# A change to a kernel

A Trainium2 kernel in Tile. Each change is traced through the code before it is run; then its result is given, and at the end why.

## The reference

~~~python
import numpy as np
import jax
import jax.numpy as jnp
def _softmax(x, axis=-1):
    return jax.nn.softmax(x, axis=axis)
def _gelu(x):
    return jax.nn.gelu(x, approximate=True)
def _silu(x):
    return jax.nn.silu(x)
def _sigmoid(x):
    return jax.nn.sigmoid(x)
def _layernorm(x, axis=-1, eps=1e-05):
    m = jnp.mean(x, axis=axis, keepdims=True)
    v = jnp.var(x, axis=axis, keepdims=True)
    return (x - m) / jnp.sqrt(v + eps)
def _scatter_add(tgt, idx, src, axis=0):
    return tgt.at[idx].add(src)
def _segment_sum(src, seg, n):
    return jax.ops.segment_sum(src, seg, n)
kernel_name = 'mk_macaron_d1_jaxref_r8_a52be8'
def setup_inputs(seed: int=0):
    np.random.seed(seed)
    _w = jnp.asarray
    def _L0_attn_setup():
        import jax, jax.numpy as jnp
        import numpy as np
        E = 256
        H = 3
        key = jax.random.key(seed)
        ks = jax.random.split(key, 6)
        B, N = (4, 256)
        x = jax.random.normal(ks[0], (B, N, E), dtype=jnp.float32)
        Wq = jax.random.normal(ks[1], (H, E, E), dtype=jnp.float32) * 0.02
        Wk = jax.random.normal(ks[2], (H, E, E), dtype=jnp.float32) * 0.02
        Wv = jax.random.normal(ks[3], (H, E, E), dtype=jnp.float32) * 0.02
        fc_w = jax.random.normal(ks[4], (E, E), dtype=jnp.float32) * 0.02
        fc_b = jax.random.normal(ks[5], (E,), dtype=jnp.float32) * 0.02
        return {'x': x, 'Wq': Wq, 'Wk': Wk, 'Wv': Wv, 'fc_w': fc_w, 'fc_b': fc_b}
    _L0_attn_in = _L0_attn_setup()
    def _L0_ffn_setup():
        import jax, jax.numpy as jnp
        import numpy as np
        B, S, H = (1, 128, 256)
        F = 128
        E = 16
        K = 2
        NS = 1
        ROUTE_SCALE = 1.0
        key = jax.random.key(seed)
        ks = jax.random.split(key, 8)
        def w(k, shape, fan_in):
            return jax.random.normal(k, shape, jnp.float32) * fan_in ** (-0.5)
        return {'hidden_states': jax.random.normal(ks[0], (B, S, H), jnp.float32), 'gate_w': w(ks[1], (H, E), H), 'expert_bias': jnp.zeros((E,), jnp.float32), 'shared_gate_w': w(ks[2], (H, F * NS), H), 'shared_up_w': w(ks[3], (H, F * NS), H), 'shared_down_w': w(ks[4], (F * NS, H), F * NS), 'experts_gate_up': w(ks[5], (E, H, 2 * F), H), 'experts_down': w(ks[6], (E, F, H), F)}
    _L0_ffn_in = _L0_ffn_setup()
    _d = {'L0_attn_x': _L0_attn_in['x'], 'L0_attn_Wq': _L0_attn_in['Wq'], 'L0_attn_Wk': _L0_attn_in['Wk'], 'L0_attn_Wv': _L0_attn_in['Wv'], 'L0_attn_fc_w': _L0_attn_in['fc_w'], 'L0_attn_fc_b': _L0_attn_in['fc_b'], 'L0_ffn_gate_w': _L0_ffn_in['gate_w'], 'L0_ffn_expert_bias': _L0_ffn_in['expert_bias'], 'L0_ffn_shared_gate_w': _L0_ffn_in['shared_gate_w'], 'L0_ffn_shared_up_w': _L0_ffn_in['shared_up_w'], 'L0_ffn_shared_down_w': _L0_ffn_in['shared_down_w'], 'L0_ffn_experts_gate_up': _L0_ffn_in['experts_gate_up'], 'L0_ffn_experts_down': _L0_ffn_in['experts_down']}
    _x0 = _d['L0_attn_x']
    _d['L0_attn_x'] = jax.random.normal(jax.random.fold_in(jax.random.key(seed), 1), (4, 512, 256), dtype=_x0.dtype)
    del _x0
    return _d
def reference(L0_attn_x, L0_attn_Wq, L0_attn_Wk, L0_attn_Wv, L0_attn_fc_w, L0_attn_fc_b, L0_ffn_gate_w, L0_ffn_expert_bias, L0_ffn_shared_gate_w, L0_ffn_shared_up_w, L0_ffn_shared_down_w, L0_ffn_experts_gate_up, L0_ffn_experts_down):
    def _L0_attn_ref(x, Wq, Wk, Wv, fc_w, fc_b):
        import jax, jax.numpy as jnp
        import numpy as np
        E = 256
        H = 3
        Q = jnp.einsum('bne,hde->hbnd', x, Wq)
        K = jnp.einsum('bne,hde->hbnd', x, Wk)
        V = jnp.einsum('bne,hde->hbnd', x, Wv)
        scale = 1.0 / jnp.sqrt(jnp.float32(E))
        scores = jnp.einsum('hbnd,hbmd->hbnm', Q, K) * scale
        w = jax.nn.softmax(scores, axis=2)
        attn = jnp.einsum('hbnm,hbmd->hbnd', w, V)
        mean = jnp.mean(attn, axis=0)
        return mean @ fc_w.T + fc_b
    def _L0_ffn_ref(hidden_states, gate_w, expert_bias, shared_gate_w, shared_up_w, shared_down_w, experts_gate_up, experts_down):
        import jax, jax.numpy as jnp
        import numpy as np
        B, S, H = (1, 128, 256)
        F = 128
        E = 16
        K = 2
        NS = 1
        ROUTE_SCALE = 1.0
        b, s, h = hidden_states.shape
        x = hidden_states.reshape(-1, h)
        T = x.shape[0]
        router_logits = (x @ gate_w).astype(jnp.float32)
        scores = jax.nn.sigmoid(router_logits)
        _, selected = jax.lax.top_k(scores + expert_bias[None, :], K)
        top_scores = jnp.take_along_axis(scores, selected, axis=1)
        top_scores = top_scores / (top_scores.sum(-1, keepdims=True) + 1e-20)
        top_scores = top_scores * ROUTE_SCALE
        shared = jax.nn.silu(x @ shared_gate_w) * (x @ shared_up_w) @ shared_down_w
        comb = jnp.zeros((T, E), jnp.float32).at[jnp.arange(T)[:, None], selected].add(top_scores)
        routed = jnp.zeros_like(x)
        for e in range(E):
            gu = x @ experts_gate_up[e]
            g, u = jnp.split(gu, 2, axis=-1)
            routed = routed + comb[:, e:e + 1] * (jax.nn.silu(g) * u @ experts_down[e])
        return (shared + routed).reshape(b, s, h)
    x = L0_attn_x
    x = x + 0.5 * _L0_ffn_ref(_layernorm(x, axis=-1), L0_ffn_gate_w, L0_ffn_expert_bias, L0_ffn_shared_gate_w, L0_ffn_shared_up_w, L0_ffn_shared_down_w, L0_ffn_experts_gate_up, L0_ffn_experts_down)
    x = x + _L0_attn_ref(_layernorm(x, axis=-1), L0_attn_Wq, L0_attn_Wk, L0_attn_Wv, L0_attn_fc_w, L0_attn_fc_b)
    x = x + 0.5 * _L0_ffn_ref(_layernorm(x, axis=-1), L0_ffn_gate_w, L0_ffn_expert_bias, L0_ffn_shared_gate_w, L0_ffn_shared_up_w, L0_ffn_shared_down_w, L0_ffn_experts_gate_up, L0_ffn_experts_down)
    return x
_drawn_inputs = setup_inputs
def setup_inputs(seed=0):
    import zlib
    import numpy as np
    out = dict(_drawn_inputs(seed))
    spreads = {'L0_ffn_expert_bias': (0.0, 0.1)}
    factors = {'L0_attn_Wq': 8.0,
     'L0_attn_Wk': 8.0,
     'L0_attn_Wv': 6.719,
     'L0_attn_fc_w': 7.094,
     'L0_attn_fc_b': 4.942}
    for name, (base, spread) in spreads.items():
        noise = np.random.default_rng([zlib.crc32(name.encode()), seed]).standard_normal(out[name].shape)
        drawn = base * np.exp(spread * noise) if base else spread * noise
        out[name] = jnp.asarray(drawn.astype(out[name].dtype))
    for name, factor in factors.items():
        out[name] = (out[name] * factor).astype(out[name].dtype)
    return out
~~~

## The kernel

This version passes the check below.

~~~python
from contextlib import ExitStack
import concourse.bass as bass
import concourse.tile as tile
from concourse import mybir
from concourse._compat import with_exitstack
from concourse.masks import make_identity
F32 = mybir.dt.float32
BF16 = mybir.dt.bfloat16
F16 = mybir.dt.float16
I32 = mybir.dt.int32
AF = mybir.ActivationFunctionType
ALU = mybir.AluOpType
AX = mybir.AxisListType
P = 128
@with_exitstack
def tile_macaron_block(
    ctx: ExitStack,
    tc: tile.TileContext,
    x: bass.AP,
    Wq: bass.AP,
    Wk: bass.AP,
    Wv: bass.AP,
    fc_w: bass.AP,
    fc_b: bass.AP,
    gate_w: bass.AP,
    expert_bias: bass.AP,
    shared_gate_w: bass.AP,
    shared_up_w: bass.AP,
    shared_down_w: bass.AP,
    experts_gate_up: bass.AP,
    experts_down: bass.AP,
    out: bass.AP,
):
    nc = tc.nc
    B, N, H = x.shape
    NH = Wq.shape[0]
    NE = gate_w.shape[1]
    F = shared_gate_w.shape[1]
    NJ = N // P
    NC = H // P
    NT = B * NJ
    NK = 2
    NS = (NK * NT * P + NE * (P - 1)) // P
    EPS = 1e-5
    BIG = 3.0e38
    MAGIC = 12582912.0
    CEIL = 0.5 - 1.0 / (2 * P)
    assert F == P and N == 512
    const = ctx.enter_context(tc.tile_pool(name="const", bufs=1))
    weights = ctx.enter_context(tc.tile_pool(name="weights", bufs=1))
    acts = ctx.enter_context(tc.tile_pool(name="acts", bufs=1))
    small = ctx.enter_context(tc.tile_pool(name="small", bufs=4))
    route = ctx.enter_context(tc.tile_pool(name="route", bufs=1))
    work = ctx.enter_context(tc.tile_pool(name="work", bufs=2))
    att = ctx.enter_context(tc.tile_pool(name="att", bufs=2))
    dram = ctx.enter_context(tc.tile_pool(name="dram", bufs=1, space=bass.MemoryType.DRAM))
    psum = ctx.enter_context(tc.tile_pool(name="psum", bufs=3, space=bass.MemoryType.PSUM))
    xs = []
    for b in range(B):
        xb = acts.tile([P, NJ, H], F32, tag=f"x{b}", name=f"x{b}")
        nc.sync.dma_start(out=xb, in_=x[b].rearrange("(p j) h -> p j h", j=NJ))
        xs.append(xb)
    def load_rows(dram, name, eng):
        t = weights.tile([P, NC, dram.shape[1]], F32, tag=name, name=name)
        eng.dma_start(out=t, in_=dram.rearrange("(c p) f -> p c f", p=P))
        return t
    wr = load_rows(gate_w, "wr", nc.scalar)
    bias_bc = const.tile([P, NE], F32, tag="bias_bc", name="bias_bc")
    nc.scalar.dma_start(out=bias_bc, in_=expert_bias.partition_broadcast(P))
    sg = load_rows(shared_gate_w, "sg", nc.scalar)
    su = load_rows(shared_up_w, "su", nc.scalar)
    sd = weights.tile([P, H], F32, tag="sd", name="sd")
    nc.scalar.dma_start(out=sd, in_=shared_down_w)
    fcb_bc = const.tile([P, H], F32, tag="fcb_bc", name="fcb_bc")
    nc.sync.dma_start(out=fcb_bc, in_=fc_b.partition_broadcast(P))
    fcw = load_rows(fc_w, "fcw", nc.sync)
    watts = []
    for h in range(NH):
        wh = att.tile([P, 3, NC, H], F32, tag="ex", name=f"w{h}", bufs=3)
        for i, w in enumerate((Wq, Wk, Wv)):
            nc.sync.dma_start(out=wh[:, i], in_=w[h].rearrange("(c p) f -> p c f", p=P))
        watts.append([wh[:, i] for i in range(3)])
    gu = weights.tile([P, NE, NC, 2 * F], F32, tag="gu", name="gu")
    dn = weights.tile([P, NE, H], F32, tag="dn", name="dn")
    for e in range(NE):
        nc.sync.dma_start(
            out=gu[:, e], in_=experts_gate_up[e].rearrange("(c p) f -> p c f", p=P)
        )
        nc.sync.dma_start(out=dn[:, e], in_=experts_down[e])
    ident = const.tile([P, P], F32, tag="ident", name="ident")
    make_identity(nc, ident)
    eps = const.tile([P, 1], F32, tag="eps", name="eps")
    nc.gpsimd.memset(eps, EPS)
    def iota(name, pattern, base, mult, dtype=F32):
        n = 1
        for _, k in pattern:
            n *= k
        t = const.tile([P, n], dtype, tag=name, name=name)
        nc.gpsimd.iota(
            t, pattern=pattern, base=base, channel_multiplier=mult,
            allow_small_or_imprecise_dtypes=True,
        )
        return t
    rev = iota("rev", [[-1, NE]], NE, 0)
    col = iota("col", [[1, P]], 0, 0)
    cols = iota("cols", [[1, NS]], 0, 0)
    tok = iota("tok", [[P, NT]], 0, 1)
    ones = const.tile([P, P], BF16, tag="ones", name="ones")
    nc.gpsimd.memset(ones, 1.0)
    one_e = const.tile([P, NE], F32, tag="one_e", name="one_e")
    nc.gpsimd.memset(one_e, 1.0)
    row = iota("row", [[0, 1]], 0, 1)
    before = const.tile([P, P], BF16, tag="before", name="before")
    nc.vector.tensor_scalar(before, col, row[:, 0:1], None, ALU.is_gt)
    def layernorm_T(b, which, keep=None):
        n = f"{which}_{b}"
        mv = small.tile([P, NJ, 2], F32, tag="mv", name=f"mv_{n}")
        for j in range(NJ):
            st = small.tile([P, 6], F32, tag="st", name=f"st_{n}_{j}")
            nc.vector.bn_stats(out=st, in_=xs[b][:, j, :])
            nc.vector.bn_aggr(out=mv[:, j, :], in_=st)
        std = small.tile([P, NJ], F32, tag="std", name=f"std_{n}")
        nc.scalar.activation(std, mv[:, :, 1], AF.Sqrt, bias=eps)
        rstd = small.tile([P, NJ], F32, tag="rstd", name=f"rstd_{n}")
        nc.vector.reciprocal(rstd, std)
        pts = [psum.tile([P, N], F32, tag="dn", name=f"pt_{n}_{c}") for c in range(NC)]
        xn = work.tile([P, NJ, H], F32, tag="xn", name=f"xn_{n}")
        for j in range(NJ):
            nc.vector.tensor_scalar(
                xn[:, j, :], xs[b][:, j, :], mv[:, j, 0:1], rstd[:, j : j + 1],
                ALU.subtract, ALU.mult,
            )
            for c in range(NC):
                nc.tensor.transpose(
                    pts[c][:, j * P : (j + 1) * P], xn[:, j, c * P : (c + 1) * P], ident
                )
        if keep is not None:
            nc.scalar.dma_start(
                out=keep[b * N : (b + 1) * N, :].rearrange("(j p) h -> p j h", p=P), in_=xn
            )
        xnT = acts.tile([P, NC, N], F32, tag=f"xnT{b}", name=f"xnT_{n}")
        nc.scalar.copy(xnT[:, 0, :], pts[0])
        nc.vector.tensor_copy(xnT[:, 1, :], pts[1])
        return xnT
    class Ffn:
        def __init__(self, which):
            self.w = which
            self.xn_d = dram.tile([NT * P, H], F32, tag=f"xn_d_{which}", name=f"xn_d_{which}")
            self.y_d = dram.tile([NS * P, H], F32, tag=f"y_d_{which}", name=f"y_d_{which}")
            self.xnT = {}
            self.psr = psum.tile([P, 512], F32, tag="rt", name=f"psr_{which}", bufs=1)
            self.one = route.tile([P, NK, NT, NE], F32, tag="one", name=f"one_{which}")
            self.fl = route.tile([P, NK, NT], F32, tag="fl", name=f"fl_{which}")
            self.rm = route.tile([P, NK, NT], F32, tag="rm", name=f"rm_{which}")
            self.wk = route.tile([P, NK, NT], F32, tag="wk", name=f"wk_{which}")
            self.m = route.tile([P, NT, NE], BF16, tag="m", name=f"m_{which}")
            self.cum = route.tile([P, NT + 1, NE], BF16, tag="cum", name=f"cum_{which}")
            self.hot = route.tile([P, NK, NT, P], F16, tag="hot", name=f"hot_{which}")
            nc.gpsimd.memset(self.cum[:, 0, :], 0.0)
        def router(self, b):
            w = self.w
            xnT = self.xnT[b] = layernorm_T(b, f"ln{w}", self.xn_d)
            ts = slice(b * NJ, (b + 1) * NJ)
            for j in range(NJ):
                t = b * NJ + j
                for c in range(NC):
                    nc.tensor.matmul(
                        self.psr[:, t * NE : (t + 1) * NE],
                        xnT[:, c, j * P : (j + 1) * P],
                        wr[:, c, :],
                        start=(c == 0),
                        stop=(c == NC - 1),
                    )
            def t3(name):
                return small.tile([P, NJ, NE], F32, tag=name, name=f"{name}_{w}_{b}", bufs=2)
            def tk(name):
                return small.tile([P, NK, NJ], F32, tag=name, name=f"{name}_{w}_{b}", bufs=2)
            def t2(name):
                return small.tile([P, NJ], F32, tag=name, name=f"{name}_{w}_{b}", bufs=2)
            def over_e(t):
                return t.unsqueeze(2).to_broadcast([P, NJ, NE])
            def over_t(t):
                return t.unsqueeze(1).to_broadcast([P, NJ, NE])
            def over_k(t):
                return t.unsqueeze(1).to_broadcast([P, NK, NJ, NE])
            s = t3("s")
            nc.scalar.activation(
                s,
                self.psr[:, b * NJ * NE : (b + 1) * NJ * NE].rearrange("p (t e) -> p t e", e=NE),
                AF.Sigmoid,
            )
            key = t3("key")
            nc.vector.tensor_tensor(key, s, over_t(bias_bc), ALU.add)
            for k in range(NK):
                top, first = t2(f"top{k}"), t2(f"first{k}")
                eq, one = t3(f"eq{k}"), self.one[:, k, ts, :]
                nc.vector.tensor_reduce(top, key, AX.X, ALU.max)
                nc.vector.tensor_tensor(eq, key, over_e(top), ALU.is_equal)
                nc.vector.tensor_tensor(eq, eq, over_t(rev), ALU.mult)
                nc.vector.tensor_reduce(first, eq, AX.X, ALU.max)
                nc.vector.tensor_tensor(one, over_t(rev), over_e(first), ALU.is_equal)
                if k == 0:
                    nc.vector.scalar_tensor_tensor(key, one, -BIG, key, ALU.mult, ALU.add)
            m = self.m[:, ts, :]
            nc.vector.tensor_tensor(m, self.one[:, 0, ts, :], self.one[:, 1, ts, :], ALU.add)
            for j in range(NJ):
                t = b * NJ + j
                nc.vector.tensor_tensor(
                    self.cum[:, t + 1, :], self.cum[:, t, :], self.m[:, t, :], ALU.add
                )
            rank = self.psk = psum.tile([P, 512], F32, tag="rk", name=f"psk_{w}_{b}", bufs=1)
            n = NJ * NE
            nc.tensor.matmul(rank[:, 0:n], before, m, start=True, stop=False)
            nc.tensor.matmul(rank[:, 0:n], ones, self.cum[:, ts, :], start=False, stop=True)
            if b == B - 1:
                nc.tensor.matmul(rank[:, n : n + NE], ones, self.cum[:, NT, :], start=True, stop=True)
            rank3 = rank[:, 0:n].rearrange("p (t e) -> p t e", e=NE)
            rk = small.tile([P, NK, NJ, NE], F32, tag="rk", name=f"rk_{w}_{b}", bufs=2)
            nc.vector.tensor_tensor(rk, self.one[:, :, ts, :], over_k(rank3), ALU.mult)
            r = tk("r")
            nc.vector.tensor_reduce(r, rk, AX.X, ALU.add)
            fl, rm = self.fl[:, :, ts], self.rm[:, :, ts]
            a, c = tk("a"), tk("c")
            nc.vector.tensor_scalar(a, r, 1.0 / P, -CEIL, ALU.mult, ALU.add)
            nc.vector.tensor_scalar(c, a, MAGIC, None, ALU.add)
            nc.vector.tensor_scalar(fl, c, -MAGIC, None, ALU.add)
            nc.vector.scalar_tensor_tensor(rm, fl, -float(P), r, ALU.mult, ALU.add)
            for k in range(NK):
                for j in range(NJ):
                    t = b * NJ + j
                    nc.vector.tensor_scalar(
                        self.hot[:, k, t, :], col, self.rm[:, k, t : t + 1], None, ALU.is_equal
                    )
            sk4 = small.tile([P, NK, NJ, NE], F32, tag="sk4", name=f"sk4_{w}_{b}", bufs=2)
            sk, den, rec = tk("sk"), t2("den"), t2("rec")
            nc.vector.tensor_tensor(sk4, self.one[:, :, ts, :], over_k(s), ALU.mult)
            nc.vector.tensor_reduce(sk, sk4, AX.X, ALU.add)
            nc.vector.tensor_tensor(den, sk[:, 0, :], sk[:, 1, :], ALU.add)
            nc.vector.tensor_scalar(den, den, 1e-20, None, ALU.add)
            nc.vector.reciprocal(rec, den)
            nc.vector.scalar_tensor_tensor(
                self.wk[:, :, ts], sk, 0.5,
                rec.unsqueeze(1).to_broadcast([P, NK, NJ]), ALU.mult, ALU.mult,
            )
        def table(self):
            w = self.w
            def te(name, dtype=F32):
                return route.tile([P, NE], dtype, tag=name, name=f"{name}_{w}")
            n = NJ * NE
            a, c, nt, incl, off = te("na"), te("nc"), te("nt"), te("incl"), te("off")
            nc.vector.tensor_scalar(a, self.psk[:, n : n + NE], 1.0 / P, CEIL, ALU.mult, ALU.add)
            nc.vector.tensor_scalar(c, a, MAGIC, None, ALU.add)
            nc.vector.tensor_scalar(nt, c, -MAGIC, None, ALU.add)
            nc.vector.tensor_tensor_scan(incl, one_e, nt, 0.0, ALU.mult, ALU.add)
            nc.vector.tensor_tensor(off, incl, nt, ALU.subtract)
            oq4 = route.tile([P, NK * NT, NE], F32, tag="oq4", name=f"oq4_{w}")
            q = route.tile([P, NK * NT], F32, tag="q", name=f"q_{w}")
            nc.vector.tensor_tensor(
                oq4, self.one.rearrange("p k t e -> p (k t) e"),
                off.unsqueeze(1).to_broadcast([P, NK * NT, NE]), ALU.mult,
            )
            nc.vector.tensor_reduce(q, oq4, AX.X, ALU.add)
            fl = self.fl.rearrange("p k t -> p (k t)")
            nc.vector.tensor_tensor(q, q, fl, ALU.add)
            ps = psum.tile([P, NS], F32, tag="rk", name=f"pst_{w}", bufs=1)
            mine = route.tile([P, NK * NT, NS], F16, tag="mine", name=f"mine_{w}")
            for i in range(NK * NT):
                t = i % NT
                nc.vector.tensor_scalar(
                    mine[:, i, :], cols, q[:, i : i + 1], tok[:, t : t + 1],
                    ALU.is_equal, ALU.mult,
                )
                nc.tensor.matmul(
                    ps, self.hot[:, i // NT, t, :], mine[:, i, :],
                    start=(i == 0), stop=(i == NK * NT - 1),
                )
            self.src = route.tile([P, NS], I32, tag="src", name=f"src_{w}")
            nc.vector.tensor_copy(self.src, ps)
            le = route.tile([1, NS, NE], F32, tag="le", name=f"le_{w}")
            ei = route.tile([1, NS], F32, tag="ei", name=f"ei_{w}")
            nc.vector.tensor_tensor(
                le, incl[0:1, :].unsqueeze(1).to_broadcast([1, NS, NE]),
                cols[0:1, :].unsqueeze(2).to_broadcast([1, NS, NE]), ALU.is_le,
            )
            nc.vector.tensor_reduce(ei, le, AX.X, ALU.add)
            self.eidx = route.tile([1, NS], I32, tag="eidx", name=f"eidx_{w}")
            nc.vector.tensor_scalar(self.eidx, ei, float(NE - 1), None, ALU.min)
            self.slot = route.tile([P, NK * NT], I32, tag="slot", name=f"slot_{w}")
            nc.vector.scalar_tensor_tensor(
                self.slot, q, float(P), self.rm.rearrange("p k t -> p (k t)"), ALU.mult, ALU.add
            )
        def shared(self, b):
            n = f"{self.w}_{b}"
            pg = psum.tile([P, N], F32, tag="mm", name=f"pg_{n}")
            pu = psum.tile([P, N], F32, tag="mm", name=f"pu_{n}")
            for ps, wt in ((pg, sg), (pu, su)):
                for c in range(NC):
                    nc.tensor.matmul(
                        ps, wt[:, c, :], self.xnT[b][:, c, :], start=(c == 0), stop=(c == NC - 1)
                    )
            h = work.tile([P, N], F32, tag="h", name=f"h_{n}")
            g = work.tile([P, N], F32, tag="g", name=f"g_{n}")
            nc.scalar.activation(g, pg, AF.Sigmoid)
            nc.vector.tensor_tensor(g, g, pg, ALU.mult)
            nc.vector.tensor_tensor(h, g, pu, ALU.mult)
            for j0 in range(0, NJ, 2):
                po = psum.tile([P, 2, H], F32, tag="dn", name=f"po_{n}_{j0}")
                for j in (j0, j0 + 1):
                    nc.tensor.matmul(
                        po[:, j - j0, :], h[:, j * P : (j + 1) * P], sd, start=True, stop=True
                    )
                xp = xs[b][:, j0 : j0 + 2, :]
                nc.vector.scalar_tensor_tensor(xp, po, 0.5, xp, ALU.mult, ALU.add)
        def experts(self):
            w = self.w
            def gather(i):
                xg = work.tile([P, H], F32, tag="xg", name=f"xg_{w}_{i}", bufs=6)
                nc.gpsimd.indirect_dma_start(
                    out=xg, out_offset=None, in_=self.xn_d,
                    in_offset=bass.IndirectOffsetOnAxis(ap=self.src[:, i : i + 1], axis=0),
                )
                return xg
            def turn(i, xg):
                pt = psum.tile([P, NC, P], F32, tag="dn", name=f"pxt_{w}_{i}")
                for c in range(NC):
                    nc.tensor.transpose(pt[:, c, :], xg[:, c * P : (c + 1) * P], ident)
                xt = work.tile([P, NC, P], F32, tag="xt", name=f"xt_{w}_{i}", bufs=3)
                nc.scalar.copy(xt, pt)
                return xt
            def up(i, xt):
                e = nc.values_load(
                    self.eidx[0:1, i : i + 1], engines=(mybir.EngineType.PE,),
                    min_val=0, max_val=NE - 1,
                    skip_runtime_bounds_check_because="the table is a count of experts, clamped",
                )
                pg = psum.tile([P, 2 * F], F32, tag="mm", name=f"peg_{w}_{i}")
                for c in range(NC):
                    nc.tensor.matmul(
                        pg, xt[:, c, :], gu[:, bass.ds(e, 1), c, :],
                        start=(c == 0), stop=(c == NC - 1),
                    )
                sig = work.tile([P, F], F32, tag="sig", name=f"sig_{w}_{i}")
                h = work.tile([P, F], F32, tag="eh", name=f"eh_{w}_{i}", bufs=3)
                nc.scalar.activation(sig, pg[:, 0:F], AF.Sigmoid)
                nc.vector.tensor_tensor(sig, sig, pg[:, 0:F], ALU.mult)
                nc.vector.tensor_tensor(h, sig, pg[:, F : 2 * F], ALU.mult)
                return e, h
            def down(i, e, h):
                pt = psum.tile([P, P], F32, tag="dn", name=f"pht_{w}_{i}")
                nc.tensor.transpose(pt, h, ident)
                hT = work.tile([P, P], F32, tag="hT", name=f"hT_{w}_{i}", bufs=3)
                nc.vector.tensor_copy(hT, pt)
                py = psum.tile([P, H], F32, tag="mm", name=f"pey_{w}_{i}")
                nc.tensor.matmul(py, hT, dn[:, bass.ds(e, 1), :], start=True, stop=True)
                y = work.tile([P, H], F32, tag="ey", name=f"ey_{w}_{i}", bufs=4)
                nc.scalar.copy(y, py)
                nc.sync.dma_start(out=self.y_d[i * P : (i + 1) * P, :], in_=y)
            xts, hs = {}, {}
            for i in range(NS + 2):
                if i < NS:
                    xts[i] = turn(i, gather(i))
                if 0 <= i - 1 < NS:
                    hs[i - 1] = up(i - 1, xts.pop(i - 1))
                if i - 2 >= 0:
                    down(i - 2, *hs.pop(i - 2))
        def combine(self, b):
            for j in range(NJ):
                t = b * NJ + j
                for k in range(NK):
                    yg = work.tile([P, H], F32, tag="xg", name=f"yg_{self.w}_{t}_{k}", bufs=6)
                    i = k * NT + t
                    nc.gpsimd.indirect_dma_start(
                        out=yg, out_offset=None, in_=self.y_d,
                        in_offset=bass.IndirectOffsetOnAxis(ap=self.slot[:, i : i + 1], axis=0),
                    )
                    xj = xs[b][:, j, :]
                    nc.vector.scalar_tensor_tensor(
                        xj, yg, self.wk[:, k, t : t + 1], xj, ALU.mult, ALU.add
                    )
    ffn = Ffn(0)
    for b in range(B):
        ffn.router(b)
    ffn.table()
    fcT = weights.tile([P, NC, H], F32, tag="fcT", name="fcT")
    for c in range(NC):
        pt = psum.tile([P, H], F32, tag="dn", name=f"ptfc_{c}")
        for o in range(NC):
            nc.tensor.transpose(
                pt[:, o * P : (o + 1) * P], fcw[:, o, c * P : (c + 1) * P], ident
            )
        nc.vector.tensor_copy(fcT[:, c, :], pt)
    A, G = [], []
    for h in range(NH):
        wq, wk, wv = watts[h]
        for res, name, lhs, rhs, by in (
            (A, "A", wq, wk, float(H) ** -0.5),
            (G, "G", wv, fcT, 1.0 / NH),
        ):
            t = weights.tile([P, NC, H], F32, tag=f"{name}{h}", name=f"{name}{h}")
            pw = psum.tile([P, NC, H], F32, tag="mm", name=f"pw{name}{h}")
            for ec in range(NC):
                for c in range(NC):
                    nc.tensor.matmul(
                        pw[:, ec, :], lhs[:, c, ec * P : (ec + 1) * P], rhs[:, c, :],
                        start=(c == 0), stop=(c == NC - 1),
                    )
            nc.scalar.mul(t, pw, by)
            res.append(t)
    for b in range(B // 2):
        ffn.shared(b)
    ffn.experts()
    ffn.combine(0)
    for b in range(B // 2, B):
        ffn.shared(b)
    ffn2 = Ffn(1)
    att_xnT = {}
    att_xnT[0] = layernorm_T(0, "lna")
    for b in range(B):
        xnT = att_xnT[b]
        fcb4 = fcb_bc.unsqueeze(1).to_broadcast([P, NJ, H])
        nc.gpsimd.tensor_tensor(xs[b], xs[b], fcb4, ALU.add)
        ys = []
        for h in range(NH):
            y = att.tile([P, NC, N], F32, tag="y", name=f"y_{b}_{h}", bufs=4)
            for fc in range(NC):
                py = psum.tile([P, N], F32, tag="mm", name=f"py_{b}_{h}_{fc}")
                for c in range(NC):
                    nc.tensor.matmul(
                        py, A[h][:, c, fc * P : (fc + 1) * P], xnT[:, c, :],
                        start=(c == 0), stop=(c == NC - 1),
                    )
                nc.vector.tensor_copy(y[:, fc, :], py)
            ys.append(y)
        es, rzs = [], []
        for h in range(NH):
            ex = att.tile([P, NJ, N], F32, tag="ex", name=f"ex_{b}_{h}", bufs=3)
            nmax = small.tile([P, NJ], F32, tag="nmax", name=f"nmax_{b}_{h}")
            z = small.tile([P, NJ], F32, tag="z", name=f"z_{b}_{h}")
            rz = small.tile([P, NJ], F32, tag="rz", name=f"rz_{b}_{h}")
            for m in range(NJ):
                pscore = psum.tile([P, N], F32, tag="mm", name=f"psc_{b}_{h}_{m}")
                for c in range(NC):
                    nc.tensor.matmul(
                        pscore, xnT[:, c, m * P : (m + 1) * P], ys[h][:, c, :],
                        start=(c == 0), stop=(c == NC - 1),
                    )
                nc.vector.tensor_reduce(
                    nmax[:, m : m + 1], pscore, AX.X, ALU.max, negate=True
                )
                nc.scalar.activation(
                    ex[:, m, :], pscore, AF.Exp,
                    bias=nmax[:, m : m + 1], accum_out=z[:, m : m + 1],
                )
            nc.vector.reciprocal(rz, z)
            es.append(ex)
            rzs.append(rz)
        if b + 1 < B:
            ffn.combine(b + 1)
            att_xnT[b + 1] = layernorm_T(b + 1, "lna")
        if b > 0:
            ffn2.router(b - 1)
        vs = []
        for h in range(NH):
            v = att.tile([P, NJ, H], F32, tag="y", name=f"v_{b}_{h}", bufs=4)
            for m in range(NJ):
                pv = psum.tile([P, H], F32, tag="mm", name=f"pv_{b}_{h}_{m}")
                for c in range(NC):
                    nc.tensor.matmul(
                        pv, xnT[:, c, m * P : (m + 1) * P], G[h][:, c, :],
                        start=(c == 0), stop=(c == NC - 1),
                    )
                nc.vector.tensor_scalar(
                    v[:, m, :], pv, rzs[h][:, m : m + 1], None, ALU.mult
                )
            vs.append(v)
        for j in range(NJ):
            pa = psum.tile([P, H], F32, tag="dn", name=f"pa_{b}_{j}")
            for h in range(NH):
                for m in range(NJ):
                    nc.tensor.matmul(
                        pa, es[h][:, m, j * P : (j + 1) * P], vs[h][:, m, :],
                        start=(h == 0 and m == 0), stop=(h == NH - 1 and m == NJ - 1),
                    )
            xj = xs[b][:, j, :]
            nc.vector.tensor_tensor(xj, xj, pa, ALU.add)
    ffn2.router(B - 1)
    ffn2.table()
    for b in range(B):
        ffn2.shared(b)
    ffn2.experts()
    for b in range(B):
        ffn2.combine(b)
        nc.sync.dma_start(out=out[b].rearrange("(p j) h -> p j h", j=NJ), in_=xs[b])
_INS = [
    "L0_attn_x", "L0_attn_Wq", "L0_attn_Wk", "L0_attn_Wv", "L0_attn_fc_w", "L0_attn_fc_b",
    "L0_ffn_gate_w", "L0_ffn_expert_bias", "L0_ffn_shared_gate_w", "L0_ffn_shared_up_w",
    "L0_ffn_shared_down_w", "L0_ffn_experts_gate_up", "L0_ffn_experts_down",
]
_OUTS = [((4, 512, 256), "float32")]
def kernel(**inputs):
    import numpy as _np
    import concourse.bacc as _bacc
    import concourse.tile as _tile
    from concourse import mybir as _mybir
    from concourse.bass_utils import run_bass_kernel_spmd as _run
    nc = _bacc.Bacc("TRN2", target_bir_lowering=False, num_devices=1)
    arrays, args = {}, []
    for name in _INS:
        a = _np.ascontiguousarray(inputs[name])
        arrays[f"in_{name}_dram"] = a
        args.append(nc.dram_tensor(f"in_{name}_dram", a.shape, _mybir.dt.from_np(a.dtype), kind="ExternalInput").ap())
    for i, (shape, dtype) in enumerate(_OUTS):
        dt = _mybir.dt.from_np(_np.dtype(dtype))
        args.append(nc.dram_tensor(f"out_{i}_dram", shape, dt, kind="ExternalOutput").ap())
    with _tile.TileContext(nc) as tc:
        tile_macaron_block(tc, *args)
    r = _run(nc, [arrays], core_ids=[0])
    got = tuple(r.results[0][f"out_{i}_dram"] for i in range(len(_OUTS)))
    return got[0]
~~~

## The check

Each version is built for the chip and then run in the instruction-level simulator with its race detector on. The run must end, and the outputs must be finite and agree with the reference within bounds. A version can fail by a data race, a semaphore race, a deadlock, NaN or inf, wrong values, a read of memory that it has not written, or a refusal by the build. The simulator fills memory that was never written with NaN and refuses most reads of bytes that still belong to an earlier tile. Tile gives a tile its slot at its first write; tiles of one tag take their slots in the order in which the code first writes them, while other ready work may be reordered; a deadlock over slots is found when the kernel is built.

## Change 1, to the kernel above

~~~diff
--- before.py
+++ after.py
@@ -2,6 +2,7 @@
 import concourse.bass as bass
 import concourse.tile as tile
 from concourse import mybir
+from concourse.bass_types import dram_disjoint_views
 from concourse._compat import with_exitstack
 from concourse.masks import make_identity
 F32 = mybir.dt.float32
@@ -41,6 +42,10 @@
     NT = B * NJ
     NK = 2
     NS = (NK * NT * P + NE * (P - 1)) // P
+    T = NT * P
+    W = H + 2
+    S = T + P
+    ROWS = NE * S + P
     EPS = 1e-5
     BIG = 3.0e38
     MAGIC = 12582912.0
@@ -103,8 +108,16 @@
         return t
     rev = iota("rev", [[-1, NE]], NE, 0)
     col = iota("col", [[1, P]], 0, 0)
-    cols = iota("cols", [[1, NS]], 0, 0)
-    tok = iota("tok", [[P, NT]], 0, 1)
+    spare = iota("spare", [[P, NS]], NK * T, 1)
+    place = iota("place", [[T, NK], [N, B], [1, NJ]], 0, NJ)
+    place = place.rearrange("p (k t) -> p k t", k=NK)
+    starts = iota("starts", [[S, NE]], 0, 0)
+    region = const.tile([P, NE], BF16, tag="region", name="region")
+    nc.gpsimd.memset(region, 0.0)
+    nc.gpsimd.tensor_copy(region[0:1, :], starts[0:1, :])
+    nowhere = const.tile([P, W], F32, tag="nowhere", name="nowhere")
+    nc.gpsimd.memset(nowhere, 0.0)
+    nc.gpsimd.memset(nowhere[:, H : H + 1], 1.0e6)
     ones = const.tile([P, P], BF16, tag="ones", name="ones")
     nc.gpsimd.memset(ones, 1.0)
     one_e = const.tile([P, NE], F32, tag="one_e", name="one_e")
@@ -112,7 +125,7 @@
     row = iota("row", [[0, 1]], 0, 1)
     before = const.tile([P, P], BF16, tag="before", name="before")
     nc.vector.tensor_scalar(before, col, row[:, 0:1], None, ALU.is_gt)
-    def layernorm_T(b, which, keep=None):
+    def layernorm_T(b, which):
         n = f"{which}_{b}"
         mv = small.tile([P, NJ, 2], F32, tag="mv", name=f"mv_{n}")
         for j in range(NJ):
@@ -124,42 +137,42 @@
         rstd = small.tile([P, NJ], F32, tag="rstd", name=f"rstd_{n}")
         nc.vector.reciprocal(rstd, std)
         pts = [psum.tile([P, N], F32, tag="dn", name=f"pt_{n}_{c}") for c in range(NC)]
-        xn = work.tile([P, NJ, H], F32, tag="xn", name=f"xn_{n}")
+        xn = work.tile([P, NK, NJ, W], F32, tag="xn", name=f"xn_{n}")
         for j in range(NJ):
             nc.vector.tensor_scalar(
-                xn[:, j, :], xs[b][:, j, :], mv[:, j, 0:1], rstd[:, j : j + 1],
+                xn[:, 0, j, 0:H], xs[b][:, j, :], mv[:, j, 0:1], rstd[:, j : j + 1],
                 ALU.subtract, ALU.mult,
             )
             for c in range(NC):
                 nc.tensor.transpose(
-                    pts[c][:, j * P : (j + 1) * P], xn[:, j, c * P : (c + 1) * P], ident
-                )
-        if keep is not None:
-            nc.scalar.dma_start(
-                out=keep[b * N : (b + 1) * N, :].rearrange("(j p) h -> p j h", p=P), in_=xn
-            )
+                    pts[c][:, j * P : (j + 1) * P], xn[:, 0, j, c * P : (c + 1) * P], ident
+                )
         xnT = acts.tile([P, NC, N], F32, tag=f"xnT{b}", name=f"xnT_{n}")
         nc.scalar.copy(xnT[:, 0, :], pts[0])
         nc.vector.tensor_copy(xnT[:, 1, :], pts[1])
-        return xnT
+        return xnT, xn
     class Ffn:
         def __init__(self, which):
             self.w = which
-            self.xn_d = dram.tile([NT * P, H], F32, tag=f"xn_d_{which}", name=f"xn_d_{which}")
-            self.y_d = dram.tile([NS * P, H], F32, tag=f"y_d_{which}", name=f"y_d_{which}")
+            self.xn_d = dram.tile([ROWS, W], F32, tag=f"xn_d_{which}", name=f"xn_d_{which}")
+            self.y_d = dram.tile(
+                [NK * T + NS * P, H], F32, tag=f"y_d_{which}", name=f"y_d_{which}"
+            )
+            self.xn_v = dram_disjoint_views(self.xn_d, NK * NT + NE)
+            self.y_v = dram_disjoint_views(self.y_d, NS)
             self.xnT = {}
             self.psr = psum.tile([P, 512], F32, tag="rt", name=f"psr_{which}", bufs=1)
             self.one = route.tile([P, NK, NT, NE], F32, tag="one", name=f"one_{which}")
-            self.fl = route.tile([P, NK, NT], F32, tag="fl", name=f"fl_{which}")
-            self.rm = route.tile([P, NK, NT], F32, tag="rm", name=f"rm_{which}")
-            self.wk = route.tile([P, NK, NT], F32, tag="wk", name=f"wk_{which}")
             self.m = route.tile([P, NT, NE], BF16, tag="m", name=f"m_{which}")
             self.cum = route.tile([P, NT + 1, NE], BF16, tag="cum", name=f"cum_{which}")
-            self.hot = route.tile([P, NK, NT, P], F16, tag="hot", name=f"hot_{which}")
             nc.gpsimd.memset(self.cum[:, 0, :], 0.0)
+            nc.scalar.dma_start(out=self.xn_d[NE * S : ROWS, :], in_=nowhere)
+            nc.scalar.dma_start(out=self.y_d[NK * T : NK * T + P, :], in_=nowhere[:, 0:H])
         def router(self, b):
             w = self.w
-            xnT = self.xnT[b] = layernorm_T(b, f"ln{w}", self.xn_d)
+            xnT, xn = layernorm_T(b, f"ln{w}")
+            self.xnT[b] = xnT
+            nc.scalar.copy(xn[:, 1, :, 0:H], xn[:, 0, :, 0:H])
             ts = slice(b * NJ, (b + 1) * NJ)
             for j in range(NJ):
                 t = b * NJ + j
@@ -210,8 +223,9 @@
                 )
             rank = self.psk = psum.tile([P, 512], F32, tag="rk", name=f"psk_{w}_{b}", bufs=1)
             n = NJ * NE
-            nc.tensor.matmul(rank[:, 0:n], before, m, start=True, stop=False)
-            nc.tensor.matmul(rank[:, 0:n], ones, self.cum[:, ts, :], start=False, stop=True)
+            nc.tensor.matmul(rank[:, 0:n], ones, over_t(region), start=True, stop=False)
+            nc.tensor.matmul(rank[:, 0:n], ones, self.cum[:, ts, :], start=False, stop=False)
+            nc.tensor.matmul(rank[:, 0:n], before, m, start=False, stop=True)
             if b == B - 1:
                 nc.tensor.matmul(rank[:, n : n + NE], ones, self.cum[:, NT, :], start=True, stop=True)
             rank3 = rank[:, 0:n].rearrange("p (t e) -> p t e", e=NE)
@@ -219,18 +233,8 @@
             nc.vector.tensor_tensor(rk, self.one[:, :, ts, :], over_k(rank3), ALU.mult)
             r = tk("r")
             nc.vector.tensor_reduce(r, rk, AX.X, ALU.add)
-            fl, rm = self.fl[:, :, ts], self.rm[:, :, ts]
-            a, c = tk("a"), tk("c")
-            nc.vector.tensor_scalar(a, r, 1.0 / P, -CEIL, ALU.mult, ALU.add)
-            nc.vector.tensor_scalar(c, a, MAGIC, None, ALU.add)
-            nc.vector.tensor_scalar(fl, c, -MAGIC, None, ALU.add)
-            nc.vector.scalar_tensor_tensor(rm, fl, -float(P), r, ALU.mult, ALU.add)
-            for k in range(NK):
-                for j in range(NJ):
-                    t = b * NJ + j
-                    nc.vector.tensor_scalar(
-                        self.hot[:, k, t, :], col, self.rm[:, k, t : t + 1], None, ALU.is_equal
-                    )
+            pos = small.tile([P, NK, NJ], I32, tag="pos", name=f"pos_{w}_{b}", bufs=2)
+            nc.vector.tensor_copy(pos, r)
             sk4 = small.tile([P, NK, NJ, NE], F32, tag="sk4", name=f"sk4_{w}_{b}", bufs=2)
             sk, den, rec = tk("sk"), t2("den"), t2("rec")
             nc.vector.tensor_tensor(sk4, self.one[:, :, ts, :], over_k(s), ALU.mult)
@@ -239,56 +243,47 @@
             nc.vector.tensor_scalar(den, den, 1e-20, None, ALU.add)
             nc.vector.reciprocal(rec, den)
             nc.vector.scalar_tensor_tensor(
-                self.wk[:, :, ts], sk, 0.5,
+                xn[:, :, :, H + 1], sk, 0.5,
                 rec.unsqueeze(1).to_broadcast([P, NK, NJ]), ALU.mult, ALU.mult,
             )
+            nc.gpsimd.tensor_copy(xn[:, :, :, H], place[:, :, ts])
+            for k in range(NK):
+                for j in range(NJ):
+                    nc.gpsimd.indirect_dma_start(
+                        out=self.xn_v[k * NT + b * NJ + j],
+                        out_offset=bass.IndirectOffsetOnAxis(ap=pos[:, k, j : j + 1], axis=0),
+                        in_=xn[:, k, j, :], in_offset=None,
+                    )
         def table(self):
             w = self.w
-            def te(name, dtype=F32):
-                return route.tile([P, NE], dtype, tag=name, name=f"{name}_{w}")
-            n = NJ * NE
-            a, c, nt, incl, off = te("na"), te("nc"), te("nt"), te("incl"), te("off")
-            nc.vector.tensor_scalar(a, self.psk[:, n : n + NE], 1.0 / P, CEIL, ALU.mult, ALU.add)
+            def te(name, n=NE, dtype=F32):
+                return route.tile([P, n], dtype, tag=name, name=f"{name}_{w}")
+            cnt = self.psk[:, NJ * NE : (NJ + 1) * NE]
+            a, c, nt, incl = te("na"), te("nc"), te("nt"), te("incl")
+            end = te("end", dtype=I32)
+            nc.vector.tensor_tensor(end, cnt, starts, ALU.add)
+            for e in range(NE):
+                r = nc.values_load(
+                    end[0:1, e : e + 1], engines=(mybir.EngineType.SP,),
+                    min_val=0, max_val=ROWS - P,
+                    skip_runtime_bounds_check_because="no expert has more than T pairs",
+                )
+                nc.sync.dma_start(out=self.xn_v[NK * NT + e][bass.ds(r, P), :], in_=nowhere)
+            nc.vector.tensor_scalar(a, cnt, 1.0 / P, CEIL, ALU.mult, ALU.add)
             nc.vector.tensor_scalar(c, a, MAGIC, None, ALU.add)
             nc.vector.tensor_scalar(nt, c, -MAGIC, None, ALU.add)
             nc.vector.tensor_tensor_scan(incl, one_e, nt, 0.0, ALU.mult, ALU.add)
-            nc.vector.tensor_tensor(off, incl, nt, ALU.subtract)
-            oq4 = route.tile([P, NK * NT, NE], F32, tag="oq4", name=f"oq4_{w}")
-            q = route.tile([P, NK * NT], F32, tag="q", name=f"q_{w}")
-            nc.vector.tensor_tensor(
-                oq4, self.one.rearrange("p k t e -> p (k t) e"),
-                off.unsqueeze(1).to_broadcast([P, NK * NT, NE]), ALU.mult,
-            )
-            nc.vector.tensor_reduce(q, oq4, AX.X, ALU.add)
-            fl = self.fl.rearrange("p k t -> p (k t)")
-            nc.vector.tensor_tensor(q, q, fl, ALU.add)
-            ps = psum.tile([P, NS], F32, tag="rk", name=f"pst_{w}", bufs=1)
-            mine = route.tile([P, NK * NT, NS], F16, tag="mine", name=f"mine_{w}")
-            for i in range(NK * NT):
-                t = i % NT
-                nc.vector.tensor_scalar(
-                    mine[:, i, :], cols, q[:, i : i + 1], tok[:, t : t + 1],
-                    ALU.is_equal, ALU.mult,
-                )
-                nc.tensor.matmul(
-                    ps, self.hot[:, i // NT, t, :], mine[:, i, :],
-                    start=(i == 0), stop=(i == NK * NT - 1),
-                )
-            self.src = route.tile([P, NS], I32, tag="src", name=f"src_{w}")
-            nc.vector.tensor_copy(self.src, ps)
-            le = route.tile([1, NS, NE], F32, tag="le", name=f"le_{w}")
-            ei = route.tile([1, NS], F32, tag="ei", name=f"ei_{w}")
-            nc.vector.tensor_tensor(
-                le, incl[0:1, :].unsqueeze(1).to_broadcast([1, NS, NE]),
-                cols[0:1, :].unsqueeze(2).to_broadcast([1, NS, NE]), ALU.is_le,
-            )
+            le, skip = te("le"), te("skip")
+            ei, rows = te("ei", 1), te("rows", 1)
+            self.eidx, self.row0 = te("eidx", 1, I32), te("row0", 1, I32)
+            nc.vector.tensor_scalar(le, incl, row[:, 0:1], None, ALU.is_le)
+            nc.vector.tensor_scalar(skip, nt, -float(P), float(S), ALU.mult, ALU.add)
             nc.vector.tensor_reduce(ei, le, AX.X, ALU.add)
-            self.eidx = route.tile([1, NS], I32, tag="eidx", name=f"eidx_{w}")
+            nc.vector.tensor_tensor(skip, le, skip, ALU.mult)
+            nc.vector.tensor_reduce(rows, skip, AX.X, ALU.add)
+            nc.vector.scalar_tensor_tensor(rows, row, float(P), rows, ALU.mult, ALU.add)
+            nc.vector.tensor_scalar(self.row0, rows, float(NE * S), None, ALU.min)
             nc.vector.tensor_scalar(self.eidx, ei, float(NE - 1), None, ALU.min)
-            self.slot = route.tile([P, NK * NT], I32, tag="slot", name=f"slot_{w}")
-            nc.vector.scalar_tensor_tensor(
-                self.slot, q, float(P), self.rm.rearrange("p k t -> p (k t)"), ALU.mult, ALU.add
-            )
         def shared(self, b):
             n = f"{self.w}_{b}"
             pg = psum.tile([P, N], F32, tag="mm", name=f"pg_{n}")
@@ -313,12 +308,14 @@
                 nc.vector.scalar_tensor_tensor(xp, po, 0.5, xp, ALU.mult, ALU.add)
         def experts(self):
             w = self.w
-            def gather(i):
-                xg = work.tile([P, H], F32, tag="xg", name=f"xg_{w}_{i}", bufs=6)
-                nc.gpsimd.indirect_dma_start(
-                    out=xg, out_offset=None, in_=self.xn_d,
-                    in_offset=bass.IndirectOffsetOnAxis(ap=self.src[:, i : i + 1], axis=0),
-                )
+            def load(i):
+                xg = work.tile([P, W], F32, tag="xg", name=f"xg_{w}_{i}", bufs=8)
+                r = nc.values_load(
+                    self.row0[i : i + 1, 0:1], engines=(mybir.EngineType.SP,),
+                    min_val=0, max_val=ROWS - P,
+                    skip_runtime_bounds_check_because="no tile lies behind the last region",
+                )
+                nc.sync.dma_start(out=xg, in_=self.xn_d[bass.ds(r, P), :])
                 return xg
             def turn(i, xg):
                 pt = psum.tile([P, NC, P], F32, tag="dn", name=f"pxt_{w}_{i}")
@@ -329,7 +326,7 @@
                 return xt
             def up(i, xt):
                 e = nc.values_load(
-                    self.eidx[0:1, i : i + 1], engines=(mybir.EngineType.PE,),
+                    self.eidx[i : i + 1, 0:1], engines=(mybir.EngineType.PE,),
                     min_val=0, max_val=NE - 1,
                     skip_runtime_bounds_check_because="the table is a count of experts, clamped",
                 )
@@ -345,7 +342,7 @@
                 nc.vector.tensor_tensor(sig, sig, pg[:, 0:F], ALU.mult)
                 nc.vector.tensor_tensor(h, sig, pg[:, F : 2 * F], ALU.mult)
                 return e, h
-            def down(i, e, h):
+            def down(i, xg, e, h):
                 pt = psum.tile([P, P], F32, tag="dn", name=f"pht_{w}_{i}")
                 nc.tensor.transpose(pt, h, ident)
                 hT = work.tile([P, P], F32, tag="hT", name=f"hT_{w}_{i}", bufs=3)
@@ -353,30 +350,30 @@
                 py = psum.tile([P, H], F32, tag="mm", name=f"pey_{w}_{i}")
                 nc.tensor.matmul(py, hT, dn[:, bass.ds(e, 1), :], start=True, stop=True)
                 y = work.tile([P, H], F32, tag="ey", name=f"ey_{w}_{i}", bufs=4)
-                nc.scalar.copy(y, py)
-                nc.sync.dma_start(out=self.y_d[i * P : (i + 1) * P, :], in_=y)
-            xts, hs = {}, {}
+                nc.scalar.mul(y, py, xg[:, H + 1 : W])
+                to = work.tile([P, 1], I32, tag="to", name=f"to_{w}_{i}", bufs=4)
+                nc.vector.tensor_tensor(to, xg[:, H : H + 1], spare[:, i : i + 1], ALU.min)
+                nc.gpsimd.indirect_dma_start(
+                    out=self.y_v[i], out_offset=bass.IndirectOffsetOnAxis(ap=to, axis=0),
+                    in_=y, in_offset=None,
+                )
+            xgs, xts, hs = {}, {}, {}
             for i in range(NS + 2):
                 if i < NS:
-                    xts[i] = turn(i, gather(i))
+                    xgs[i] = load(i)
+                    xts[i] = turn(i, xgs[i])
                 if 0 <= i - 1 < NS:
                     hs[i - 1] = up(i - 1, xts.pop(i - 1))
                 if i - 2 >= 0:
-                    down(i - 2, *hs.pop(i - 2))
+                    down(i - 2, xgs.pop(i - 2), *hs.pop(i - 2))
         def combine(self, b):
-            for j in range(NJ):
-                t = b * NJ + j
-                for k in range(NK):
-                    yg = work.tile([P, H], F32, tag="xg", name=f"yg_{self.w}_{t}_{k}", bufs=6)
-                    i = k * NT + t
-                    nc.gpsimd.indirect_dma_start(
-                        out=yg, out_offset=None, in_=self.y_d,
-                        in_offset=bass.IndirectOffsetOnAxis(ap=self.slot[:, i : i + 1], axis=0),
-                    )
-                    xj = xs[b][:, j, :]
-                    nc.vector.scalar_tensor_tensor(
-                        xj, yg, self.wk[:, k, t : t + 1], xj, ALU.mult, ALU.add
-                    )
+            for k in range(NK):
+                yg = att.tile([P, NJ, H], F32, tag="y", name=f"yg_{self.w}_{b}_{k}", bufs=4)
+                r = k * T + b * N
+                nc.sync.dma_start(
+                    out=yg, in_=self.y_d[r : r + N, :].rearrange("(p j) h -> p j h", j=NJ)
+                )
+                nc.vector.tensor_tensor(xs[b], xs[b], yg, ALU.add)
     ffn = Ffn(0)
     for b in range(B):
         ffn.router(b)
@@ -414,7 +411,7 @@
         ffn.shared(b)
     ffn2 = Ffn(1)
     att_xnT = {}
-    att_xnT[0] = layernorm_T(0, "lna")
+    att_xnT[0], _ = layernorm_T(0, "lna")
     for b in range(B):
         xnT = att_xnT[b]
         fcb4 = fcb_bc.unsqueeze(1).to_broadcast([P, NJ, H])
@@ -456,7 +453,7 @@
             rzs.append(rz)
         if b + 1 < B:
             ffn.combine(b + 1)
-            att_xnT[b + 1] = layernorm_T(b + 1, "lna")
+            att_xnT[b + 1], _ = layernorm_T(b + 1, "lna")
         if b > 0:
             ffn2.router(b - 1)
         vs = []
~~~

### Trace

1. The diff in order.
   - Constants: T=2048, W=258, S=2176, ROWS=16·2176+128=34944. NS stays (4096+2032)//128=47.
   - Const tiles: `spare`, `place`, `starts`, `region`, `nowhere` come in; `cols` and `tok` go.
   - `layernorm_T`: `xn` becomes [128,2,4,258], `keep` and its DMA go, and a pair is returned.
   - `Ffn.__init__`: larger `xn_d` and `y_d`, 48 and 47 disjoint views, two initial DMAs; `fl`, `rm`, `wk`, `hot` go.
   - `router`: a third rank matmul, `pos`, and row scatters into `xn_v`.
   - `table`: sentinel DMAs at `end`, then `eidx` and `row0` as [128,1].
   - `experts`: dynamic row loads, a weight in `scalar.mul`, a scatter into `y_v`. `combine`: plain loads under tag `y`.

2. Names. Do removed names still have readers? `cols`, `tok`, `hot`, `fl`, `rm`, `slot`, `src` and `wk` were read only in the replaced lines of `router`, `table`, `experts` and `combine`. `col` still feeds `before`. `row` is made before `table` runs. All three callers of `layernorm_T` unpack two values. Closed.

3. Space. `xn` grows from 2·4096 to 2·8256 bytes and `xg` from 6144 to 8256, about 10.4 KB. `hot` (8192), `mine` (3008), `oq4` (2048) and the old `le` (3008) leave. The new constants take about 1.5 KB. SBUF therefore shrinks, and PSUM loses `pst`, which shared tag `rk`.

4. Is the rank exact? `region` is bf16 and holds 2176e = 17e·128. 17e is at most 255, eight significant bits, so it is exact. Only partition 0 is nonzero, so `ones` summed over partitions gives 2176e on every output row. The three matmuls are one group: `start=True, stop=False`, then twice `start=False`, all on columns 0..63. For b=3 the count group at 64..79 starts after that group ends. The Trainium skill's PSUM page says `first_mm` clears bits over the bank, not data, so the finished rank survives. `over_t(region)` is [128,4,16], the same shape as `m`, with a zero step on a read. Position = 2176e + pairs before, at most 34687, exact in fp32 and I32.

5. Are all 258 columns of a scattered row written? Half 0, columns 0..255: the normalise loop. Half 1: `nc.scalar.copy(xn[:, 1, :, 0:H], ...)`. Column 257: the weight instruction over `[:, :, :, H + 1]`. Column 256: `place[:, :, ts]`. All stand before the scatters. The attention call leaves half 1 unwritten, but reads only half 0, columns 0..255.

6. Token order. `xs[b]` holds token 512b+4p+j. `place` is 2048k+512b+j+4p; for k=1, b=3, j=3, p=127 that is 4095. `combine` loads rows 2048k+512b.. as `(p j)`, which matches.

7. Do scatters and sentinels overlap, since the views remove their mutual order? Positions are unique inside an expert, 2176e..2176e+cnt−1. The sentinel begins at 2176e+cnt and has 128 rows; cnt ≤ 2048 keeps it below 2176(e+1). For e=15 `end` is at most 34688, below the declared 34816. The initial `nowhere` rows are 34816..34943. No byte is shared.

8. What does a tile read? cnt=0 gives 0.496, rounded to 0; cnt=1 gives 0.504, rounded to 1; cnt=128 gives 1.496, rounded to 1: a ceiling. On partition i, `le` marks finished experts, and `rows` = Σ(2176−128·nt)+128i = 2176e+128(i−off). Reading at most 127 rows past cnt lands in the sentinel. A tile past the total is clamped to 34816, the `nowhere` rows. Every byte read has a writer.

9. Are those reads ordered behind the view writes? They use `self.xn_d`, the parent, whereas writers use `xn_v`. The views are made from that parent through a helper named for disjoint views, and the first write is by the parent. The helper's body is not printed, so the parent-to-view edge is not shown line by line. No printed line drops it.

10. Output scatter. A real row has place ≤4095 and `spare` ≥4096, so min returns the place; a sentinel has 1e6, so min returns 4096+128i+p, ending at 4096+46·128+127=10111 in a tensor of 10112 rows. Targets are unique across tiles. Every pair is in exactly one tile, so rows 0..4095 are all written before `combine` reads the parent. The initial write on 4096..4223 can meet only tile 0's spare rows; it is issued in `__init__`, through the parent, ahead of `y_v[0]`.

11. Values. Column 257 already carries 0.5, and `combine` only adds; sentinel rows are zeros with weight 0, so nothing nonfinite arises. `scalar.mul` takes [128,1] as scale, which the Trainium skill's ScalarE page allows as a pointer operand. `end` has one PSUM input, within the VectorE limit of one. GpSimd touches only SBUF in the new copies.

12. Slots. Does tag `y` with 4 slots block? In batch b, three `ys`, then two `yg`, then three `vs`. The second `yg` needs a free slot, such as that of `ys[0]`, last read by the scores already written above; those do not read `yg`. `vs` waits on adds that need only `yg` and `xs`. Tag `xg` holds about three live tiles out of 8: `xg` i is last read in `down(i)` at trip i+2. `xn` with two slots frees once its scatters land, and these wait on no later `xn`.

13. Registers: `row0[i : i + 1, 0:1]` and `eidx` now come from partition i rather than partition 0. They are one-element loads, not lane operations, and row0 and eidx are written on all 128 partitions. The Trainium skill does not say anything against it.

14. Forecast: arithmetic, coverage and slots close. The riskiest new access is `self.xn_d[bass.ds(r, P), :]` after scatters through views; step 8 settles its bytes, and its order rests on reading the parent of the views. A pass is expected, with a DRAM race as the residual risk.

Verdict before the run: it passes the check (chance of passing: 75 in 100).

### Result

The version passed the check. It also gave the right result on a Trainium2 chip.

## Why change 1 passed

A near version produced NaN or inf:

~~~text
NonfiniteError: xn_d_0_175 has 17286 nan elements, 52.34375%
~~~

From that version to this one (the hunks that bear on the fault; one other is left out):

~~~diff
--- before.py
+++ after.py
@@ -45,5 +45,6 @@
     T = NT * P
     W = H + 2
-    ROWS = (NE - 1) * T + NS * P
+    S = T + P
+    ROWS = NE * S + P
     EPS = 1e-5
     BIG = 3.0e38
@@ -109,12 +110,13 @@
     col = iota("col", [[1, P]], 0, 0)
     spare = iota("spare", [[P, NS]], NK * T, 1)
-    place = iota("place", [[T, NK], [N, B], [1, NJ]], 0, NJ, I32)
+    place = iota("place", [[T, NK], [N, B], [1, NJ]], 0, NJ)
     place = place.rearrange("p (k t) -> p k t", k=NK)
+    starts = iota("starts", [[S, NE]], 0, 0)
     region = const.tile([P, NE], BF16, tag="region", name="region")
     nc.gpsimd.memset(region, 0.0)
-    nc.gpsimd.iota(
-        region[0:1, :], pattern=[[T, NE]], base=0, channel_multiplier=0,
-        allow_small_or_imprecise_dtypes=True,
-    )
+    nc.gpsimd.tensor_copy(region[0:1, :], starts[0:1, :])
+    nowhere = const.tile([P, W], F32, tag="nowhere", name="nowhere")
+    nc.gpsimd.memset(nowhere, 0.0)
+    nc.gpsimd.memset(nowhere[:, H : H + 1], 1.0e6)
     ones = const.tile([P, P], BF16, tag="ones", name="ones")
     nc.gpsimd.memset(ones, 1.0)
@@ -157,5 +159,5 @@
                 [NK * T + NS * P, H], F32, tag=f"y_d_{which}", name=f"y_d_{which}"
             )
-            self.xn_v = dram_disjoint_views(self.xn_d, NK * NT)
+            self.xn_v = dram_disjoint_views(self.xn_d, NK * NT + NE)
             self.y_v = dram_disjoint_views(self.y_d, NS)
             self.xnT = {}
@@ -165,4 +167,6 @@
             self.cum = route.tile([P, NT + 1, NE], BF16, tag="cum", name=f"cum_{which}")
             nc.gpsimd.memset(self.cum[:, 0, :], 0.0)
+            nc.scalar.dma_start(out=self.xn_d[NE * S : ROWS, :], in_=nowhere)
+            nc.scalar.dma_start(out=self.y_d[NK * T : NK * T + P, :], in_=nowhere[:, 0:H])
         def router(self, b):
             w = self.w
@@ -255,44 +259,30 @@
             def te(name, n=NE, dtype=F32):
                 return route.tile([P, n], dtype, tag=name, name=f"{name}_{w}")
-            n = NJ * NE
-            cnt = te("cnt")
+            cnt = self.psk[:, NJ * NE : (NJ + 1) * NE]
             a, c, nt, incl = te("na"), te("nc"), te("nt"), te("incl")
-            nc.vector.tensor_copy(cnt, self.psk[:, n : n + NE])
+            end = te("end", dtype=I32)
+            nc.vector.tensor_tensor(end, cnt, starts, ALU.add)
+            for e in range(NE):
+                r = nc.values_load(
+                    end[0:1, e : e + 1], engines=(mybir.EngineType.SP,),
+                    min_val=0, max_val=ROWS - P,
+                    skip_runtime_bounds_check_because="no expert has more than T pairs",
+                )
+                nc.sync.dma_start(out=self.xn_v[NK * NT + e][bass.ds(r, P), :], in_=nowhere)
             nc.vector.tensor_scalar(a, cnt, 1.0 / P, CEIL, ALU.mult, ALU.add)
             nc.vector.tensor_scalar(c, a, MAGIC, None, ALU.add)
             nc.vector.tensor_scalar(nt, c, -MAGIC, None, ALU.add)
             nc.vector.tensor_tensor_scan(incl, one_e, nt, 0.0, ALU.mult, ALU.add)
-            M = NE - 1
-            le, skip, le_s = te("le", M), te("skip", M), te("le_s", M)
+            le, skip = te("le"), te("skip")
             ei, rows = te("ei", 1), te("rows", 1)
             self.eidx, self.row0 = te("eidx", 1, I32), te("row0", 1, I32)
-            nc.vector.tensor_scalar(le, incl[:, 0:M], row[:, 0:1], None, ALU.is_le)
-            nc.vector.tensor_scalar(skip, nt[:, 0:M], -float(P), float(T), ALU.mult, ALU.add)
+            nc.vector.tensor_scalar(le, incl, row[:, 0:1], None, ALU.is_le)
+            nc.vector.tensor_scalar(skip, nt, -float(P), float(S), ALU.mult, ALU.add)
             nc.vector.tensor_reduce(ei, le, AX.X, ALU.add)
-            nc.vector.tensor_tensor(le_s, le, skip, ALU.mult)
-            nc.vector.tensor_reduce(rows, le_s, AX.X, ALU.add)
-            nc.vector.tensor_copy(self.eidx, ei)
-            nc.vector.scalar_tensor_tensor(
-                self.row0, row, float(P), rows, ALU.mult, ALU.add
-            )
-            ends, step, le_e = te("ends"), te("step", M), te("le_e", M)
-            past, left = te("past", 1), te("left", 1)
-            diag = te("diag", NS, BF16)
-            self.used, self.free = te("used", NS, I32), te("free", NS, I32)
-            nc.vector.tensor_tensor(ends, incl, nt, ALU.subtract)
-            nc.vector.scalar_tensor_tensor(ends, ends, float(P), cnt, ALU.mult, ALU.add)
-            nc.vector.tensor_tensor(step, ends[:, 1:NE], ends[:, 0:M], ALU.subtract)
-            nc.vector.tensor_tensor(le_e, le, step, ALU.mult)
-            nc.vector.tensor_reduce(past, le_e, AX.X, ALU.add)
-            nc.vector.tensor_tensor(past, past, ends[:, 0:1], ALU.add)
-            nc.vector.scalar_tensor_tensor(left, row, -float(P), past, ALU.mult, ALU.add)
-            nc.vector.tensor_scalar(left, left, 0.0, float(P), ALU.max, ALU.min)
-            nc.vector.tensor_scalar(diag, ident[:, 0:NS], left[:, 0:1], None, ALU.mult)
-            pv = psum.tile([P, NS], F32, tag="rk", name=f"pleft_{w}", bufs=1)
-            nc.tensor.matmul(pv, ones, diag, start=True, stop=True)
-            nc.vector.tensor_scalar(self.used, pv, row[:, 0:1], -1.0, ALU.is_gt, ALU.mult)
-            nc.vector.scalar_tensor_tensor(
-                self.free, pv, row[:, 0:1], spare, ALU.is_le, ALU.mult
-            )
+            nc.vector.tensor_tensor(skip, le, skip, ALU.mult)
+            nc.vector.tensor_reduce(rows, skip, AX.X, ALU.add)
+            nc.vector.scalar_tensor_tensor(rows, row, float(P), rows, ALU.mult, ALU.add)
+            nc.vector.tensor_scalar(self.row0, rows, float(NE * S), None, ALU.min)
+            nc.vector.tensor_scalar(self.eidx, ei, float(NE - 1), None, ALU.min)
         def shared(self, b):
             n = f"{self.w}_{b}"
@@ -363,8 +353,5 @@
                 nc.scalar.mul(y, py, xg[:, H + 1 : W])
                 to = work.tile([P, 1], I32, tag="to", name=f"to_{w}_{i}", bufs=4)
-                nc.vector.tensor_tensor(
-                    to, xg[:, H : H + 1].bitcast(I32), self.used[:, i : i + 1], ALU.bitwise_and
-                )
-                nc.vector.tensor_tensor(to, to, self.free[:, i : i + 1], ALU.bitwise_or)
+                nc.vector.tensor_tensor(to, xg[:, H : H + 1], spare[:, i : i + 1], ALU.min)
                 nc.gpsimd.indirect_dma_start(
                     out=self.y_v[i], out_offset=bass.IndirectOffsetOnAxis(ap=to, axis=0),
~~~

The riskiest place is `nc.sync.dma_start(out=xg, in_=self.xn_d[bass.ds(r, P), :])`: it reads 128 whole rows, while an expert's count is rarely a multiple of 128. The rows after the last pair are written by `nc.sync.dma_start(out=self.xn_v[NK * NT + e][bass.ds(r, P), :], in_=nowhere)`, at `end` = 2176e + count. Room exists because `S = T + P`, so 2048 + 128 = 2176 stays inside the region. Tiles past the total are clamped to row 34816, which `__init__` fills from `nowhere`.

The near version had neither write. Its `xn_d` received only scattered pairs, and its tiles read past each expert's last pair. The message fits one such load: 17286 / 0.5234375 = 33024 = 128·258 elements, and 17286 / 258 = 67 whole rows of NaN, leaving 61 written. The message names `xn_d_0_175`, not the reading instruction, but the load is the only printed read of `xn_d`. That version masked the rows only later, through `used` and `free` on the target index, after the read.

The deciding rule is the checker's: memory never written holds NaN. What the near version would do on a chip is not run.

The trace in hindsight. Step 8 decided it: it shows that "Reading at most 127 rows past cnt lands in the sentinel" and that later tiles go to the `nowhere` rows, so every byte read has a writer. Step 7 adds that regions, sentinels and the initial write share no row: 34688 + 128 = 34816. Step 9 rested on the body of `dram_disjoint_views`, which is not printed. The result settles, for this run, that reads through the parent stay ordered behind writes through the views, and that one-element register loads from partition i work.

To carry over. When fixed-size tiles load from a buffer filled by scattered rows, count the rows of the partly filled and the unused tiles, and find a writer for each before the load; masking the result's target afterwards does not cover the read.
